# Per-pair weighted buffers for the mixture sum, a Pool-private accumulator, and reordered work around the third and fourth batches

A Trainium2 kernel in raw Bass, reviewed for correctness before it was run.

## The reference

~~~python
import numpy as np
import jax
import jax.numpy as jnp
def _softmax(x, axis=-1):
    return jax.nn.softmax(x, axis=axis)
def _gelu(x):
    return jax.nn.gelu(x, approximate=True)
def _silu(x):
    return jax.nn.silu(x)
def _sigmoid(x):
    return jax.nn.sigmoid(x)
def _layernorm(x, axis=-1, eps=1e-05):
    m = jnp.mean(x, axis=axis, keepdims=True)
    v = jnp.var(x, axis=axis, keepdims=True)
    return (x - m) / jnp.sqrt(v + eps)
def _scatter_add(tgt, idx, src, axis=0):
    return tgt.at[idx].add(src)
def _segment_sum(src, seg, n):
    return jax.ops.segment_sum(src, seg, n)
kernel_name = 'mk_vit_tower_d1_tok_img256_r4_cb7ea9'
def setup_inputs(seed: int=0):
    np.random.seed(seed)
    _w = jnp.asarray
    def _rec_inputs():
        import jax
        import jax.numpy as jnp
        _rk = jax.random.key(seed)
        x = -7.10856e-05 + 0.999911 * jax.random.normal(jax.random.fold_in(_rk, 1), (4, 64, 128, 64), jnp.float32)
        return x
    x = _rec_inputs()
    def _L0_tok_setup():
        import jax, jax.numpy as jnp
        import numpy as np
        PATCH_LEN = 16
        STRIDE = 8
        PAD = 8
        key = jax.random.key(seed)
        k1, k2 = jax.random.split(key)
        x = jax.random.normal(k1, (32, 64, 128, 64), dtype=jnp.float32)
        in_feat = 64 * (PATCH_LEN // 2 + 1) * 2
        W = jax.random.normal(k2, (64, in_feat), dtype=jnp.float32) * 0.02
        return {'x': x, 'W': W}
    _L0_tok_all = _L0_tok_setup()
    _L0_tok_in = {k: v for k, v in _L0_tok_all.items() if k in ('W',)}
    del _L0_tok_all
    def _L0_attn_setup():
        import jax, jax.numpy as jnp
        import numpy as np
        GROUPS = 64
        EPS = 1e-05
        DIM = 64
        SEQ = 256
        BATCH = 1
        def _group_norm(y, weight, bias):
            g = y.reshape(y.shape[:-1] + (GROUPS, -1))
            mean = g.mean(axis=-1, keepdims=True)
            var = g.var(axis=-1, keepdims=True)
            g = (g - mean) * jax.lax.rsqrt(var + EPS)
            return g.reshape(y.shape) * weight + bias
        def gate_loop_operator(k, v, q, a):
            kv = (k[..., :, None] * v[..., None, :]).astype(a.dtype)
            aa = a[..., :, None]
            def binop(e_i, e_j):
                a_i, kv_i = e_i
                a_j, kv_j = e_j
                return (a_j * a_i, a_j * kv_i + kv_j)
            _, y = jax.lax.associative_scan(binop, (aa, kv), axis=1)
            y = jnp.real(y).astype(k.dtype)
            return jnp.einsum('bld,blde->ble', q, y)
        key = jax.random.key(seed)
        ks = jax.random.split(key, 7)
        ortho = jax.nn.initializers.orthogonal()
        return {'x': jax.random.normal(ks[0], (BATCH, SEQ, DIM), jnp.float32), 'wq': ortho(ks[1], (DIM, DIM), jnp.float32), 'wk': ortho(ks[2], (DIM, DIM), jnp.float32), 'wv': ortho(ks[3], (DIM, DIM), jnp.float32), 'wa': ortho(ks[4], (DIM, 2 * DIM), jnp.float32), 'wg': ortho(ks[5], (DIM, DIM), jnp.float32), 'wo': ortho(ks[6], (DIM, DIM), jnp.float32), 'gn_weight': jnp.ones((DIM,), jnp.float32), 'gn_bias': jnp.zeros((DIM,), jnp.float32), 'bias': jnp.zeros((DIM,), jnp.float32)}
    _L0_attn_all = _L0_attn_setup()
    _L0_attn_in = {k: v for k, v in _L0_attn_all.items() if k in ('wq', 'wk', 'wv', 'wa', 'wg', 'wo', 'gn_weight', 'gn_bias', 'bias')}
    del _L0_attn_all
    def _L0_ffn_setup():
        import jax, jax.numpy as jnp
        import numpy as np
        B, T, D, H, E = (16, 1024, 64, 128, 8)
        key = jax.random.key(seed)
        ks = jax.random.split(key, 5)
        x = jax.random.normal(ks[0], (B, T, D), dtype=jnp.float32)
        gate_w = jax.random.normal(ks[1], (D, E), dtype=jnp.float32) * 0.02
        gate_b = jnp.zeros((E,), dtype=jnp.float32)
        W1 = jax.random.normal(ks[2], (E, D, H), dtype=jnp.float32) * 0.02
        b1 = jnp.zeros((E, H), dtype=jnp.float32)
        W2 = jax.random.normal(ks[3], (E, H, D), dtype=jnp.float32) * 0.02
        b2 = jnp.zeros((E, D), dtype=jnp.float32)
        return {'x': x, 'gate_w': gate_w, 'gate_b': gate_b, 'W1': W1, 'b1': b1, 'W2': W2, 'b2': b2}
    _L0_ffn_all = _L0_ffn_setup()
    _L0_ffn_in = {k: v for k, v in _L0_ffn_all.items() if k in ('gate_w', 'gate_b', 'W1', 'b1', 'W2', 'b2')}
    del _L0_ffn_all
    return {'x': x, 'L0_tok_W': _L0_tok_in['W'], 'L0_attn_wq': _L0_attn_in['wq'], 'L0_attn_wk': _L0_attn_in['wk'], 'L0_attn_wv': _L0_attn_in['wv'], 'L0_attn_wa': _L0_attn_in['wa'], 'L0_attn_wg': _L0_attn_in['wg'], 'L0_attn_wo': _L0_attn_in['wo'], 'L0_attn_gn_weight': _L0_attn_in['gn_weight'], 'L0_attn_gn_bias': _L0_attn_in['gn_bias'], 'L0_attn_bias': _L0_attn_in['bias'], 'L0_ffn_gate_w': _L0_ffn_in['gate_w'], 'L0_ffn_gate_b': _L0_ffn_in['gate_b'], 'L0_ffn_W1': _L0_ffn_in['W1'], 'L0_ffn_b1': _L0_ffn_in['b1'], 'L0_ffn_W2': _L0_ffn_in['W2'], 'L0_ffn_b2': _L0_ffn_in['b2']}
def reference(x, L0_tok_W, L0_attn_wq, L0_attn_wk, L0_attn_wv, L0_attn_wa, L0_attn_wg, L0_attn_wo, L0_attn_gn_weight, L0_attn_gn_bias, L0_attn_bias, L0_ffn_gate_w, L0_ffn_gate_b, L0_ffn_W1, L0_ffn_b1, L0_ffn_W2, L0_ffn_b2):
    import jax
    import jax.numpy as jnp
    def _L0_tok_ref(x, W):
        import jax, jax.numpy as jnp
        import numpy as np
        PATCH_LEN = 16
        STRIDE = 8
        PAD = 8
        B, C, T, V = x.shape
        xp = jnp.pad(x, ((0, 0), (0, 0), (0, PAD), (0, 0)), mode='edge')
        Tp = T + PAD
        N = (Tp - PATCH_LEN) // STRIDE + 1
        idx = jnp.arange(N)[:, None] * STRIDE + jnp.arange(PATCH_LEN)[None, :]
        patches = xp[:, :, idx, :]
        patches = jnp.transpose(patches, (0, 4, 2, 3, 1))
        xf = jnp.fft.rfft(patches, axis=-2, norm='ortho')
        F = xf.shape[-2]
        x_real = xf.real.reshape(B, V, N, F * C)
        x_imag = xf.imag.reshape(B, V, N, F * C)
        x_emb = jnp.concatenate([x_real, x_imag], axis=-1)
        x_emb = x_emb @ W.T
        return x_emb.reshape(B, V * N, -1)
    def _L0_attn_ref(x, wq, wk, wv, wa, wg, wo, gn_weight, gn_bias, bias):
        import jax, jax.numpy as jnp
        import numpy as np
        GROUPS = 64
        EPS = 1e-05
        DIM = 64
        SEQ = 256
        BATCH = 1
        def _group_norm(y, weight, bias):
            g = y.reshape(y.shape[:-1] + (GROUPS, -1))
            mean = g.mean(axis=-1, keepdims=True)
            var = g.var(axis=-1, keepdims=True)
            g = (g - mean) * jax.lax.rsqrt(var + EPS)
            return g.reshape(y.shape) * weight + bias
        def gate_loop_operator(k, v, q, a):
            kv = (k[..., :, None] * v[..., None, :]).astype(a.dtype)
            aa = a[..., :, None]
            def binop(e_i, e_j):
                a_i, kv_i = e_i
                a_j, kv_j = e_j
                return (a_j * a_i, a_j * kv_i + kv_j)
            _, y = jax.lax.associative_scan(binop, (aa, kv), axis=1)
            y = jnp.real(y).astype(k.dtype)
            return jnp.einsum('bld,blde->ble', q, y)
        q = x @ wq
        k = x @ wk
        v = x @ wv
        g = x @ wg
        a = (x @ wa).astype(jnp.float32)
        a_real, a_imag = jnp.split(a, 2, axis=-1)
        a_complex = jax.nn.sigmoid(a_real) * jnp.exp(1j * a_imag)
        y = gate_loop_operator(k, v, q, a_complex)
        y = _group_norm(y, gn_weight, gn_bias)
        y = y * jax.nn.silu(g)
        return y @ wo + bias
    def _L0_ffn_ref(x, gate_w, gate_b, W1, b1, W2, b2):
        import jax, jax.numpy as jnp
        import numpy as np
        B, T, D, H, E = (16, 1024, 64, 128, 8)
        Bb, Tt, Dd = x.shape
        Ee = gate_w.shape[1]
        xf = x.reshape(-1, Dd)
        N = xf.shape[0]
        logits = xf @ gate_w + gate_b
        probs = jax.nn.softmax(logits, axis=-1)
        top2_vals, top2_idx = jax.lax.top_k(probs, 2)
        cw = jnp.zeros((N, Ee), dtype=xf.dtype).at[jnp.arange(N)[:, None], top2_idx].add(top2_vals)
        def step(acc, params):
            w1, bb1, w2, bb2, we = params
            h = jax.nn.gelu(xf @ w1 + bb1, approximate=False)
            y = h @ w2 + bb2
            return (acc + we[:, None] * y, None)
        out, _ = jax.lax.scan(step, jnp.zeros_like(xf), (W1, b1, W2, b2, cw.T))
        return out.reshape(Bb, Tt, Dd)
    h = _L0_tok_ref(x, L0_tok_W)
    h = h + _L0_attn_ref(_layernorm(h, axis=-1), L0_attn_wq, L0_attn_wk, L0_attn_wv, L0_attn_wa, L0_attn_wg, L0_attn_wo, L0_attn_gn_weight, L0_attn_gn_bias, L0_attn_bias)
    h = h + _L0_ffn_ref(_layernorm(h, axis=-1), L0_ffn_gate_w, L0_ffn_gate_b, L0_ffn_W1, L0_ffn_b1, L0_ffn_W2, L0_ffn_b2)
    return h
_drawn_inputs = setup_inputs
def setup_inputs(seed=0):
    import zlib
    import numpy as np
    out = dict(_drawn_inputs(seed))
    spreads = {'L0_attn_gn_weight': (1.0, 0.2),
     'L0_attn_gn_bias': (0.0, 0.1),
     'L0_attn_bias': (0.0, 0.1),
     'L0_ffn_gate_b': (0.0, 0.1),
     'L0_ffn_b1': (0.0, 0.8),
     'L0_ffn_b2': (0.0, 0.1)}
    factors = {'L0_ffn_W1': 6.915, 'L0_ffn_W2': 5.901}
    for name, (base, spread) in spreads.items():
        noise = np.random.default_rng([zlib.crc32(name.encode()), seed]).standard_normal(out[name].shape)
        drawn = base * np.exp(spread * noise) if base else spread * noise
        out[name] = jnp.asarray(drawn.astype(out[name].dtype))
    for name, factor in factors.items():
        out[name] = (out[name] * factor).astype(out[name].dtype)
    return out
~~~

## The kernel before

This version passed the check below.

Parts that the change does not touch are left out, as marked.

~~~python
from contextlib import ExitStack
import concourse.bass as bass
from concourse import mybir
ALU = mybir.AluOpType
ACT = mybir.ActivationFunctionType
F32 = mybir.dt.float32
F32R = mybir.dt.float32r
BF16 = mybir.dt.bfloat16
AX_X = mybir.AxisListType.X
B, C, T, V = 4, 64, 128, 64
WIN, HOP = 16, 8
NF = WIN // 2 + 1
G = 2 * NF
NWIN = T // HOP
D = 64
E, H = 8, 128
EPS = 1e-5
P = 128
DLO = 4
DHI = D // DLO
NG = 8
NCH = 2 * B
CH = 512
PAIRS = E // 2
WARM = 11
RS = 2
def vit_layer(nc, x, W, wg, wo, gn_bias, attn_bias, gate_w, gate_b, W1, b1, W2, b2, dft, ident, center, rank, out):
    ctx = ExitStack()
    with ctx:
        def sb(name, shape, dt=F32):
            return ctx.enter_context(nc.sbuf_tensor(name, shape, dt))
        def sem(name):
            return ctx.enter_context(nc.semaphore(name))
# ... lines 34 to 54 left out
        b1_sb = sb("b1_sb", [P, E])
        b2_sb = sb("b2_sb", [P, PAIRS])
        expo = sb("expo", [P, NG])
        hT_sb = sb("hT_sb", [P, CH])
        h_sb = sb("h_sb", [P, NG, D])
        hb_sb = sb("hb_sb", [P, NG, D])
        g_sb = sb("g_sb", [P, NG * D])
        th_sb = sb("th_sb", [P, NG * D])
        s_sb = sb("s_sb", [P, NG * D])
        sT_sb = sb("sT_sb", [P, CH])
        st1 = sb("st1", [P, NG, 6])
        st2 = sb("st2", [P, NG, 6])
        sm1 = sb("sm1", [P, 6, NG])
        sm2 = sb("sm2", [P, 6, NG])
        h2_all = sb("h2_all", [P, NCH * 4, D])
        xc_sb = sb("xc_sb", [P, NG, D])
        xn_sb = sb("xn_sb", [P, NG, D])
        split_sb = sb("split_sb", [P, NG, RS, D])
        xT_all = sb("xT_all", [P, NCH * CH], F32R)
        lz = sb("lz", [P, 6, 2 * NG, E])
        lm = sb("lm", [P, 7, 2 * NG])
        table_sb = sb("table_sb", [P, 1])
        cw = sb("cw", [P, 2 * NG, E])
        cwT_all = sb("cwT_all", [E, NCH * CH])
        act_sb = sb("act_sb", [P, 4, CH])
        cwb_sb = sb("cwb_sb", [P, PAIRS, CH])
        yw_sb = sb("yw_sb", [P, 2, CH])
        acc_sb = sb("acc_sb", [P, CH])
        fin_sb = sb("fin_sb", [P, CH])
        y_sb = sb("y_sb", [P, 4, D])
        o_sb = sb("o_sb", [P, 4, D])
        bank = [ctx.enter_context(nc.psum_tensor(f"bank{i}", [P, 512], F32)) for i in range(8)]
        HP_PS, GP_PS, ST_PS, WO_PS, LG_PS = (bank[i] for i in (1, 2, 3, 4, 7))
        XT_PS = [bank[5], bank[6]]
        W_EFF_PS = [HP_PS, GP_PS]
        HT_PS = [bank[0], bank[6], bank[0], bank[0]]
        GATE_PS = [GP_PS] * 3 + [bank[6]]
        A_EARLY, A_LATE = [bank[0], bank[1], bank[0], bank[1]], [bank[4], bank[5], bank[0], bank[1]]
        LAST_Y_PS, FOLD_PS = [bank[6], bank[5]], [bank[7], bank[4]]
        CT_PS, Y_PS, OT_EARLY, OT_LATE = bank[2], [bank[3], bank[6]], bank[4], bank[7]
        x_first = [sem(f"x_first_{b}") for b in range(2)]
        x_ld = [sem(f"x_ld_{par}") for par in range(2)]
        w_ld, id_ld, wg_ld, wo_ld, bias_ld, vec_ld, w1_ld, w2_ld = (
            sem(n) for n in "w_ld id_ld wg_ld wo_ld bias_ld vec_ld w1_ld w2_ld".split())
        warm_set, zeroed = sem("warm_set"), sem("zeroed")
        weff_mm, weff_ready, wgc_mm, wgc_ready = (sem(n) for n in "weff_mm weff_ready wgc_mm wgc_ready".split())
        wo_ready, gw_ready, w1_ready = (sem(n) for n in "wo_ready gw_ready w1_ready".split())
        tok_done, hT_ready, hp_done, hg_done, h_ready, var1, rstd1, g_ready, tanh_done = (
# ... lines 103 to 105 left out
        xt_done, xT_ready, lg_done, z_ready, exp_done, cw_ready, ct_done, cwT_ready = (
            sem(n) for n in "xt_done xT_ready lg_done z_ready exp_done cw_ready ct_done cwT_ready".split())
        cwb_ld = [sem(f"cwb_ld_{k}") for k in range(PAIRS)]
        mm1_done, gelu_done, mm2_done, weighted, added, ot_done, y1_done, y_ready, out_st = (
            sem(n) for n in "mm1_done gelu_done mm2_done weighted added ot_done y1_done y_ready out_st".split())
        fold_ready, last_mm2, last_weighted, last_added, folded = (
            sem(n) for n in "fold_ready last_mm2 last_weighted last_added folded".split())
        dve_step = sem("dve_step")
        def grp(ap):
            return ap.rearrange("p (j h d) -> p j h d", j=4, h=2)
        def is_first(c):
            return isinstance(c, int) and c == 0
        def move_w_eff(copy, n):
            for hop in range(2):
                src = W_EFF_PS[n][:, 0:256].rearrange("c (h l k s) -> c k s h l", h=8, l=DLO, k=2)[:, hop, :, :, :]
                dst = w_eff[:, hop, :, :].rearrange("c s (m h l) -> c m s h l", l=DLO, m=2)[:, n, :, :, :]
                copy(dst, src).then_inc(weff_ready, 1)
        block = ctx.enter_context(nc.Block())
        @block.sync
        def _(sp):
# ... lines 126 to 148 left out
            for b in (2, 3):
# ... lines 150 to 152 left out
                if b == 2:
                    sp.dma_start(gate_b_b[:, :], gate_b.rearrange("(o e) -> o e", o=1).to_broadcast([P, E])).then_inc(vec_ld, 16)
                    sp.dma_start(rank_b[:, :], rank.to_broadcast([P, E])).then_inc(vec_ld, 16)
                    sp.dma_start(b1_sb[:, :], b1.rearrange("e h -> h e"), allow_slow_non_contiguous=True).then_inc(vec_ld, 16)
                    b2v = b2.rearrange("(k i) d -> i d k", i=2)
                    for i in range(2):
                        sp.dma_start(gw_raw[64 * i:64 * i + 64, :], gate_w).then_inc(vec_ld, 16)
                        sp.dma_start(b2_sb[64 * i:64 * i + 64, :], b2v[i], allow_slow_non_contiguous=True).then_inc(vec_ld, 16)
                    sp.dma_start(w2_sb[:, :, :], W2.rearrange("e h d -> h e d")).then_inc(w2_ld, 16)
            ov = out.rearrange("b (v h k j) d -> b h k v j d", h=2, k=2, j=4)
            def load_cwb(c, k):
                if k == 0:
                    sp.wait_ge(cwT_ready, c + 1)
                if c:
                    sp.wait_ge(weighted, PAIRS * (c - 1) + k + 1)
                for i in range(2):
                    e = 2 * k + i
                    sp.dma_start(cwb_sb[64 * i:64 * i + 64, k, :],
                                 cwT_all[e:e + 1, None, c * CH:(c + 1) * CH].to_broadcast([1, D, CH])
                                 ).then_inc(cwb_ld[k], 16)
            def store(b, hi, ready):
# ... lines 174 to 176 left out
            for c in range(NCH):
                for k in range(PAIRS):
                    load_cwb(c, k)
                    if k == 1 and c > 1:
                        store((c - 2) // 2, (c - 2) % 2, c - 1)
            store(B - 1, 0, NCH - 1)
            store(B - 1, 1, NCH + 1)
            sp.wait_ge(out_st, 32 * NCH)
        @block.gpsimd
        def _(pool):
            for t in (wg_bd, wo_bd):
                nc.gpsimd.memset(t[:, :], 0.0).then_inc(zeroed, 1)
            nc.gpsimd.memset(expo[:, :], -0.5).then_inc(zeroed, 1)
            pool.wait_ge(zeroed, 3)
            pool.wait_ge(id_ld, 16)
            nc.gpsimd.tensor_tensor(fold_sb[:, :], ident_sb[:, 0:D], ident_sb[:, D:P], ALU.add).then_inc(fold_ready, 1)
            pool.wait_ge(bias_ld, 16)
            def add_bias(b):
                pool.wait_ge(h_ready, b + 1)
                if b:
                    pool.wait_ge(h2_ready, b)
                nc.gpsimd.tensor_tensor(hb_sb[:, :, :], h_sb[:, :, :], bias_b[:, None, :].to_broadcast([P, NG, D]),
                                        ALU.add).then_inc(hb_ready, 1)
            def rsqrt(sm, ready, done, b):
                pool.wait_ge(ready, b + 1)
                nc.gpsimd.tensor_tensor(sm[:, 5, :], sm[:, 4, :], expo[:, :], ALU.pow).then_inc(done, 1)
            def low_part(b):
                pool.wait_ge(xn_ready, b + 1)
                pool.wait_ge(xh_ready, b + 1)
                nc.gpsimd.tensor_tensor(split_sb[:, :, 1, :], xn_sb[:, :, :], split_sb[:, :, 0, :], ALU.subtract
                                        ).then_inc(xl_ready, 1)
            def accumulate(c, k):
                pool.wait_ge(weighted, PAIRS * c + k + 1)
                dst = acc_sb if k < PAIRS - 1 else fin_sb
                if k > 1:
                    pool.wait_ge(added, 3 * c + k - 1)
                if k == PAIRS - 1 and not is_first(c):
                    pool.wait_ge(ot_done, c)
                nc.gpsimd.tensor_tensor(dst[:, :], yw_sb[:, k % 2, :], acc_sb[:, :], ALU.add).then_inc(added, 1)
            for b in range(3):
                if b:
                    rsqrt(sm2, var2, rstd2, b - 1)
                rsqrt(sm1, var1, rstd1, b)
                if b:
                    low_part(b - 1)
                add_bias(b)
            rsqrt(sm1, var1, rstd1, 3)
            rsqrt(sm2, var2, rstd2, 2)
            add_bias(3)
            accumulate(0, 1)
            low_part(2)
            accumulate(0, 2)
            accumulate(0, 3)
            rsqrt(sm2, var2, rstd2, 3)
            accumulate(1, 1)
            low_part(3)
            accumulate(1, 2)
            accumulate(1, 3)
            for c in range(2, 4):
                for k in range(1, PAIRS):
                    accumulate(c, k)
            accumulate(4, 1)
            with pool.Fori(5, NCH) as c:
                accumulate(c - 1, 2)
                accumulate(c - 1, 3)
                accumulate(c, 1)
        @block.scalar
        def _(act):
            act.dma_start(dft_sb[:, :, :].rearrange("k h n -> k (h n)"), dft).then_inc(w_ld, 16)
            act.dma_start(center_sb[:, :], center).then_inc(wg_ld, 16)
            act.wait_ge(zeroed, 3)
            for hi in range(2):
# ... lines 249 to 268 left out
            def evac_sT(b):
                act.wait_ge(st_done, b + 1)
                if b:
                    act.wait_ge(wo_done, b)
                nc.scalar.activation(sT_sb[:, :], (WO_PS if b == 3 else ST_PS)[:, :], ACT.Copy).then_inc(sT_ready, 1)
            def high_part(b):
                act.wait_ge(xn_ready, b + 1)
# ... lines 276 to 278 left out
            def evac_xT(b, half):
                act.wait_ge(xt_done, 2 * b + half + 1)
                c = 2 * b + half
                nc.scalar.activation(xT_all[:, c * CH:(c + 1) * CH], XT_PS[0 if b >= 2 else half][:, :], ACT.Copy
                                     ).then_inc(xT_ready, 1)
            def exp(g0, n, count):
                act.wait_ge(z_ready, count)
                nc.scalar.activation(lz[:, 2, g0:g0 + n, :], lz[:, 1, g0:g0 + n, :], ACT.Exp).then_inc(exp_done, 1)
            def evac_cwT(c):
                act.wait_ge(ct_done, c + 1)
                nc.scalar.activation(cwT_all[:, c * CH:(c + 1) * CH], CT_PS[0:E, :], ACT.Copy
                                     ).then_inc(cwT_ready, 1)
            def moe(c, k, A):
                p = PAIRS * c + k
                for i in range(2):
                    e = 2 * k + i
                    act.wait_ge(mm1_done, E * c + e + 1)
                    if i == 0 and not (is_first(c) and k < 2):
                        act.wait_ge(mm2_done, p - 1)
                    nc.scalar.activation(act_sb[:, e % 4, :], A[e % 4][:, :], ACT.Gelu, bias=b1_sb[:, e:e + 1]
# ... lines 299 to 310 left out
            evac_h(2)
            evac_xT(0, 1)
            high_part(1)
            exp(0, NG, 1)
            tanh(2)
            evac_hT(3)
            evac_xT(1, 0)
            evac_xT(1, 1)
            evac_sT(2)
            evac_h(3)
            exp(NG, NG, 2)
            act.wait_ge(vec_ld, 16 * 7)
            nc.scalar.activation(table_sb[:, :], b1_sb[:, 0:1], ACT.Gelu)
            moe(0, 0, A_EARLY)
            evac_cwT(0)
            moe(0, 1, A_EARLY)
            evac_cwT(1)
            tanh(3)
            moe(0, 2, A_EARLY)
            moe(0, 3, A_EARLY)
            evac_sT(3)
            high_part(2)
            moe(1, 0, A_EARLY)
            evac_xT(2, 0)
            moe(1, 1, A_EARLY)
            evac_xT(2, 1)
            moe(1, 2, A_EARLY)
            moe(1, 3, A_EARLY)
            evac_cwT(2)
            high_part(3)
            moe(2, 0, A_EARLY)
            moe(2, 1, A_EARLY)
            evac_xT(3, 0)
            evac_cwT(3)
            moe(2, 2, A_EARLY)
            evac_xT(3, 1)
            moe(2, 3, A_EARLY)
            moe(3, 0, A_LATE)
            exp(0, 2 * NG, 3)
            moe(3, 1, A_LATE)
            moe(3, 2, A_LATE)
            evac_cwT(4)
            moe(3, 3, A_LATE)
            evac_cwT(5)
            moe(4, 0, A_LATE)
            moe(4, 1, A_LATE)
            evac_cwT(6)
            moe(4, 2, A_LATE)
            moe(4, 3, A_LATE)
            evac_cwT(7)
            with act.Fori(5, NCH) as c:
                for k in range(PAIRS):
                    moe(c, k, A_LATE)
        @block.vector
        def _(dve):
# ... lines 366 to 392 left out
            def combine(st, sm, done, mean):
                dve.wait_ge(dve_step, steps[0])
                me, m2e, mo, m2o = (st[:, :, k] for k in (1, 2, 4, 5))
                nc.vector.tensor_tensor(sm[:, 1, :], m2e, m2o, ALU.add).then_inc(dve_step, 1)
                if mean:
                    nc.vector.tensor_tensor(sm[:, 2, :], me, mo, ALU.add).then_inc(dve_step, 1)
                nc.vector.tensor_tensor(sm[:, 0, :], me, mo, ALU.subtract).then_inc(dve_step, 1)
                steps[0] += 3 if mean else 2
                dve.wait_ge(dve_step, steps[0])
                link(nc.vector.tensor_tensor(sm[:, 3, :], sm[:, 0, :], sm[:, 0, :], ALU.mult))
                link(nc.vector.scalar_tensor_tensor(sm[:, 0, :], sm[:, 3, :], D / 4.0, sm[:, 1, :], ALU.mult, ALU.add))
                nc.vector.tensor_scalar(sm[:, 4, :], sm[:, 0, :], 1.0 / D, EPS, ALU.mult, ALU.add).then_inc(done, 1)
                if mean:
                    nc.vector.tensor_scalar(sm[:, 3, :], sm[:, 2, :], 0.5, None, ALU.mult).then_inc(dve_step, 1)
# ... lines 407 to 411 left out
            def scale_g(b):
                dve.wait_ge(rstd1, b + 1)
                dve.wait_ge(hg_done, b + 1)
                nc.vector.tensor_tensor(g_sb[:, :].rearrange("p (g d) -> p g d", g=NG),
                                        GATE_PS[b][:, :].rearrange("p (g d) -> p g d", g=NG),
                                        sm1[:, 5, :, None].to_broadcast([P, NG, D]), ALU.mult).then_inc(g_ready, 1)
            def silu(b):
                dve.wait_ge(tanh_done, b + 1)
                if b:
                    dve.wait_ge(st_done, b)
                nc.vector.scalar_tensor_tensor(s_sb[:, :], th_sb[:, :], 1.0, g_sb[:, :], ALU.add, ALU.mult
                                               ).then_inc(s_ready, 1)
            def residual(b):
                dve.wait_ge(wo_done, b + 1)
                dve.wait_ge(hb_ready, b + 1)
                nc.vector.tensor_tensor(h2_all[:, 8 * b:8 * b + 8, :].rearrange("p (h j) d -> p j h d", h=2),
                                        grp(WO_PS[:, :]), grp(hb_sb[:, :, :].rearrange("p g d -> p (g d)")),
                                        ALU.add).then_inc(h2_ready, 1)
            def ln2_moments(b):
                dve.wait_ge(h2_ready, b + 1)
                moments(h2_all[:, 8 * b:8 * b + 8, :], st2)
            def ln2_combine():
                combine(st2, sm2, var2, True)
            def ln2_center(b):
                dve.wait_ge(dve_step, steps[0])
# ... lines 437 to 445 left out
            def logits(g0, n, count):
                dve.wait_ge(lg_done, count)
                lg = LG_PS[:, 16 * g0:16 * (g0 + n)].rearrange("p (g k e) -> p g k e", g=n, k=2)
                gs, bc = slice(g0, g0 + n), [P, n, E]
                link(nc.vector.tensor_tensor(lz[:, 0, gs, :], lg[:, :, 0, :], gate_b_b[:, None, :].to_broadcast(bc), ALU.add))
                link(nc.vector.tensor_tensor(lz[:, 3, gs, :], lg[:, :, 1, :], lz[:, 0, gs, :], ALU.add))
                link(nc.vector.tensor_reduce(lm[:, 0, gs], lz[:, 3, gs, :], AX_X, ALU.max))
                nc.vector.tensor_tensor(lz[:, 1, gs, :], lz[:, 3, gs, :], lm[:, 0, gs, None].to_broadcast(bc),
                                        ALU.subtract).then_inc(z_ready, 1)
            def route_first(g0, n, count):
# ... lines 456 to 458 left out
                link(nc.vector.scalar_tensor_tensor(key, z, 0.0, rank_b[:, None, :].to_broadcast(bc), ALU.is_equal, ALU.mult))
                link(nc.vector.tensor_reduce(lm[:, 3, gs], key, AX_X, ALU.max))
                link(nc.vector.tensor_tensor(hot1, key, lm[:, 3, gs, None].to_broadcast(bc), ALU.is_equal))
                dve.wait_ge(exp_done, count)
                link(nc.vector.tensor_reduce(lm[:, 1, gs], ex, AX_X, ALU.add))
                link(nc.vector.reciprocal(lm[:, 2, gs], lm[:, 1, gs]))
            def route_second(g0, n):
                gs, bc = slice(g0, g0 + n), [P, n, E]
                ex, key, hot1, rest = (lz[:, k, gs, :] for k in (2, 3, 4, 5))
                link(nc.vector.scalar_tensor_tensor(rest, hot1, -2.0, ex, ALU.mult, ALU.add))
                link(nc.vector.tensor_reduce(lm[:, 4, gs], rest, AX_X, ALU.max))
                link(nc.vector.tensor_tensor(key, rest, lm[:, 4, gs, None].to_broadcast(bc), ALU.is_equal))
                link(nc.vector.tensor_tensor(key, key, rank_b[:, None, :].to_broadcast(bc), ALU.mult))
                link(nc.vector.tensor_reduce(lm[:, 5, gs], key, AX_X, ALU.max))
                link(nc.vector.tensor_tensor(rest, key, lm[:, 5, gs, None].to_broadcast(bc), ALU.is_equal))
            def route_weights(g0, n, ct):
                gs, bc = slice(g0, g0 + n), [P, n, E]
                ex, key, hot1, hot2 = (lz[:, k, gs, :] for k in (2, 3, 4, 5))
                link(nc.vector.tensor_tensor(key, hot1, hot2, ALU.add))
                link(nc.vector.tensor_tensor(key, ex, key, ALU.mult))
                if ct:
                    dve.wait_ge(ct_done, ct)
                nc.vector.tensor_tensor(cw[:, gs, :], key, lm[:, 2, gs, None].to_broadcast(bc), ALU.mult
                                        ).then_inc(cw_ready, 1)
            def weigh(c, k):
                p = PAIRS * c + k
                dve.wait_ge(mm2_done, p + 1)
                dve.wait_ge(cwb_ld[k], 32 * (c + 1))
                if k == 0:
                    if not is_first(c):
                        dve.wait_ge(added, 3 * c)
                elif not (is_first(c) and k < 3):
                    if k == 3:
                        dve.wait_ge(added, 3 * c + 1)
                    else:
                        dve.wait_ge(added, 3 * c)
                nc.vector.scalar_tensor_tensor((acc_sb[:, :] if k == 0 else yw_sb[:, k % 2, :]), Y_PS[k % 2][:, :],
                                               b2_sb[:, k:k + 1], cwb_sb[:, k, :], ALU.add, ALU.mult
                                               ).then_inc(weighted, 1)
            def finish(c, OT_PS):
                dve.wait_ge(ot_done, c + 1)
                ot = OT_PS[:, :].rearrange("p (j k d) -> p j k d", j=4, k=2)
                nc.vector.tensor_tensor(y_sb[:, :, :], ot[:, :, 0, :], h2_all[:, bass.ts(c, 4), :], ALU.add
                                        ).then_inc(y1_done, 1)
                dve.wait_ge(y1_done, c + 1)
                if not is_first(c):
                    dve.wait_ge(out_st, 32 * c)
                nc.vector.tensor_tensor(o_sb[:, :, :], ot[:, :, 1, :], y_sb[:, :, :], ALU.add).then_inc(y_ready, 1)
            for b in range(3):
                if b:
                    residual(b - 1)
                    ln2_moments(b - 1)
                    ln2_combine()
                ln1_stats(b)
                if b:
                    ln2_center(b - 1)
                    ln2_scale(b - 1)
                if b == 2:
                    logits(0, NG, 1)
                scale_g(b)
                silu(b)
                if b < 2:
                    prep_w1(b)
                if b == 1:
                    prep_gate()
            route_first(0, NG, 1)
            route_second(0, NG)
            logits(NG, NG, 2)
            route_weights(0, NG, 0)
            ln1_stats(3)
            residual(2)
            ln2_moments(2)
            scale_g(3)
            weigh(0, 0)
            ln2_combine()
            silu(3)
            ln2_center(2)
            weigh(0, 1)
            ln2_scale(2)
            weigh(0, 2)
            route_first(NG, NG, 2)
            weigh(0, 3)
            route_second(NG, NG)
            residual(3)
            weigh(1, 0)
            ln2_moments(3)
            ln2_combine()
            weigh(1, 1)
            route_weights(NG, NG, 2)
            ln2_center(3)
            ln2_scale(3)
            finish(0, OT_EARLY)
            weigh(1, 2)
            weigh(1, 3)
            weigh(2, 0)
            weigh(2, 1)
            finish(1, OT_EARLY)
# ... lines 556 to 563 left out
            weigh(3, 1)
            route_first(NG, NG, 3)
            weigh(3, 2)
            route_second(NG, NG)
            weigh(3, 3)
            route_weights(NG, NG, 4)
            weigh(4, 0)
            weigh(4, 1)
            finish(3, OT_LATE)
            weigh(4, 2)
            with dve.Fori(5, NCH) as c:
                weigh(c - 1, 3)
                weigh(c, 0)
                weigh(c, 1)
                finish(c - 1, OT_LATE)
                weigh(c, 2)
            dve.wait_ge(added, 3 * (NCH - 1) + 1)
            dve.wait_ge(cwb_ld[PAIRS - 1], 32 * NCH)
            for half in range(2):
                cols = slice(256 * half, 256 * half + 256)
                dve.wait_ge(last_mm2, half + 1)
                nc.vector.scalar_tensor_tensor(yw_sb[:, 1, cols], LAST_Y_PS[half][:, cols], b2_sb[:, PAIRS - 1:PAIRS],
                                               cwb_sb[:, PAIRS - 1, cols], ALU.add, ALU.mult).then_inc(last_weighted, 1)
            dve.wait_ge(weighted, PAIRS * NCH - 1)
            dve.wait_ge(ot_done, NCH - 1)
            nc.vector.tensor_tensor(fin_sb[:, :], yw_sb[:, 0, :], acc_sb[:, :], ALU.add).then_inc(last_added, 1)
            dve.wait_ge(out_st, 32 * (NCH - 1))
            for half in range(2):
                js = slice(2 * half, 2 * half + 2)
                dve.wait_ge(folded, half + 1)
                nc.vector.tensor_tensor(o_sb[:, js, :], FOLD_PS[half][:, 0:2 * D].rearrange("p (j d) -> p j d", j=2),
                                        h2_all[:, 4 * (NCH - 1) + 2 * half:4 * (NCH - 1) + 2 * half + 2, :], ALU.add
                                        ).then_inc(y_ready, 1)
        @block.tensor
        def _(pe):
            mm = nc.tensor.matmul
            pe.wait_ge(warm_set, 1)
            def keep_warm(n, size=512):
                for _ in range(n):
                    mm(bank[7][:, 0:size], warm[:, 0:P], warm[:, 0:size], start=True, stop=True, skip_group_check=True)
            keep_warm(WARM)
            pe.wait_ge(w_ld, 16 * 3)
            for h in range(DHI):
                for half in range(2):
                    ins = mm(W_EFF_PS[h // 8][64 * half:64 * half + 64, 32 * (h % 8):32 * (h % 8) + 32],
                             w_rows[:, h, :], dft_sb[:, half, :], start=h % 8 == 0, stop=h % 8 == 7, skip_group_check=True)
                if h % 8 == 7:
                    ins.then_inc(weff_mm, 1)
            pe.wait_ge(wg_ld, 16 * 3)
            mm(ST_PS[:, 0:P], center_sb[:, :], wg_bd[:, :], start=True, stop=True).then_inc(wgc_mm, 1)
            def tokenize(b, parts=range(8)):
                if b < 2:
                    pe.wait_ge(x_first[b], 16 * 4)
                elif parts[0] == 0:
                    pe.wait_ge(x_ld[b % 2], 32 + 64)
                    pe.wait_ge(hT_ready, b)
                for part in parts:
                    s, hop = part // 2, part % 2
                    if b < 2 and part == 4:
                        pe.wait_ge(x_ld[b], 32)
                    for hi in range(2):
# ... lines 625 to 637 left out
            def project_g(b):
# ... lines 639 to 642 left out
                for jj in range(4):
                    ins = mm(GATE_PS[b][:, P * jj:P * jj + P], hT_sb[:, P * jj:P * jj + P], wgc_bd[:, :],
                             start=jj == 0, stop=jj == 3, skip_group_check=True)
                ins.then_inc(hg_done, 1)
            def transpose_s(b):
# ... lines 648 to 652 left out
                for jj in range(4):
                    ins = nc.tensor.transpose((WO_PS if b == 3 else ST_PS)[:, P * jj:P * jj + P],
                                              s_sb[:, P * jj:P * jj + P], ident_sb[:, :])
                ins.then_inc(st_done, 1)
            def project_o(b):
# ... lines 658 to 660 left out
                for jj in range(4):
                    ins = mm(WO_PS[:, P * jj:P * jj + P], sT_sb[:, P * jj:P * jj + P], wo_bd[:, :],
                             start=jj == 0, stop=jj == 3, skip_group_check=True)
                ins.then_inc(wo_done, 1)
            def transpose_x(b, half):
                pe.wait_ge(xl_ready, b + 1)
                pe.wait_ge(xh_ready, b + 1)
                if b >= 2:
                    pe.wait_ge(xT_ready, 2 * b + half)
                elif b:
                    pe.wait_ge(xT_ready, half + 1)
                for j in range(4):
                    ins = nc.tensor.transpose(XT_PS[0 if b >= 2 else half][:, P * j:P * j + P],
                                              split_sb[:, 4 * half + j, :, :].rearrange("p k d -> p (k d)"), ident_sb[:, :])
                ins.then_inc(xt_done, 1)
# ... lines 676 to 694 left out
            def hidden(c, e, A):
# ... lines 696 to 701 left out
                else:
                    pe.wait_ge(gelu_done, n - (1 if A is A_EARLY else 3))
                if isinstance(c, int) and c == 3 and e == 0:
                    pe.wait_ge(y_ready, 2)
                    pe.wait_ge(xT_ready, NCH)
                xs = xT_all[:, bass.ts(c, CH)]
                mm(A[e % 4][:, :], w1_hi[:, e, :], xs, start=True, stop=False)
                mm(A[e % 4][:, :], w1_lo[:, e, :], xs, start=False, stop=True).then_inc(mm1_done, 1)
            def project_pair(c, k):
                p = PAIRS * c + k
                if is_first(c) and k < 2:
                    if k == 0:
                        pe.wait_ge(w2_ld, 16)
                        pe.wait_ge(sT_ready, 3)
                        pe.wait_ge(xT_ready, 4)
                    else:
                        pe.wait_ge(g_ready, B)
                else:
                    pe.wait_ge(weighted, p - 1)
                pe.wait_ge(gelu_done, 2 * p + 2)
                for i in range(2):
                    e = 2 * k + i
                    ins = mm(Y_PS[k % 2][64 * i:64 * i + 64, :], w2_sb[:, e, :], act_sb[:, e % 4, :], start=True, stop=True)
                ins.then_inc(mm2_done, 1)
            def transpose_out(c, OT_PS):
                pe.wait_ge(added, 3 * c + 3)
                if is_first(c):
                    pe.wait_ge(h2_ready, B)
                else:
                    pe.wait_ge(y_ready, c)
                if OT_PS is OT_LATE and isinstance(c, int):
                    pe.wait_ge(z_ready, 3)
                for jj in range(4):
                    ins = nc.tensor.transpose(OT_PS[:, P * jj:P * jj + P], fin_sb[:, P * jj:P * jj + P], ident_sb[:, :])
                ins.then_inc(ot_done, 1)
            def moe(c, k, A):
                hidden(c, 2 * k, A)
                hidden(c, 2 * k + 1, A)
                if k:
                    project_pair(c, k - 1)
                else:
                    project_pair(c - 1, PAIRS - 1)
            keep_warm(1)
            pe.wait_ge(weff_ready, 4)
# ... lines 746 to 764 left out
            project_g(2)
            pe.wait_ge(gw_ready, 1)
            gate_logits(0)
            tokenize(3)
            transpose_x(1, 0)
            transpose_x(1, 1)
            transpose_s(2)
            transpose_h(3)
            gate_logits(1)
            project_o(2)
            project_g(3)
            hidden(0, 0, A_EARLY)
            hidden(0, 1, A_EARLY)
            transpose_cw(0)
            moe(0, 1, A_EARLY)
            transpose_cw(1)
            moe(0, 2, A_EARLY)
            moe(0, 3, A_EARLY)
            transpose_s(3)
            moe(1, 0, A_EARLY)
            project_o(3)
            transpose_x(2, 0)
            moe(1, 1, A_EARLY)
            transpose_x(2, 1)
            moe(1, 2, A_EARLY)
            transpose_out(0, OT_EARLY)
            moe(1, 3, A_EARLY)
            transpose_cw(2)
            gate_logits(2)
            moe(2, 0, A_EARLY)
            moe(2, 1, A_EARLY)
            transpose_x(3, 0)
            transpose_cw(3)
            moe(2, 2, A_EARLY)
            transpose_out(1, OT_EARLY)
            transpose_x(3, 1)
            moe(2, 3, A_EARLY)
            gate_logits(3)
            moe(3, 0, A_LATE)
            moe(3, 1, A_LATE)
            transpose_out(2, OT_LATE)
            moe(3, 2, A_LATE)
            transpose_cw(4)
            moe(3, 3, A_LATE)
            transpose_cw(5)
            moe(4, 0, A_LATE)
            moe(4, 1, A_LATE)
            transpose_cw(6)
# ... lines 813 to 816 left out
            with pe.Fori(5, NCH) as c:
                moe(c, 0, A_LATE)
                moe(c, 1, A_LATE)
                moe(c, 2, A_LATE)
                transpose_out(c - 1, OT_LATE)
                moe(c, 3, A_LATE)
            pe.wait_ge(weighted, PAIRS * NCH - 2)
            pe.wait_ge(gelu_done, E * NCH)
            for half in range(2):
                cols = slice(256 * half, 256 * half + 256)
                for i in range(2):
                    e = E - 2 + i
                    ins = mm(LAST_Y_PS[half][64 * i:64 * i + 64, cols], w2_sb[:, e, :], act_sb[:, e % 4, cols],
                             start=True, stop=True)
                ins.then_inc(last_mm2, 1)
            pe.wait_ge(fold_ready, 1)
            pe.wait_ge(y_ready, NCH - 1)
            def fold(half, src, first):
                for j in range(2):
                    ins = mm(FOLD_PS[half][:, D * j:D * j + D], src[:, 256 * half + P * j:256 * half + P * j + P],
                             fold_sb[:, :], start=first and j == 0, stop=not first and j == 1, skip_group_check=True)
                return ins
            for half in range(2):
                pe.wait_ge(last_weighted, half + 1)
                fold(half, yw_sb[:, 1, :], True)
            pe.wait_ge(last_added, 1)
            for half in range(2):
                fold(half, fin_sb, False).then_inc(folded, 1)
_INS = {"x": "x", "W": "L0_tok_W", "wg": "L0_attn_wg", "wo": "L0_attn_wo", "gn_bias": "L0_attn_gn_bias",
        "attn_bias": "L0_attn_bias", "gate_w": "L0_ffn_gate_w", "gate_b": "L0_ffn_gate_b", "W1": "L0_ffn_W1",
        "b1": "L0_ffn_b1", "W2": "L0_ffn_W2", "b2": "L0_ffn_b2"}
def _constants(np):
    f, p = np.arange(NF)[:, None], np.arange(WIN)[None, :]
    angle = 2.0 * np.pi * ((f * p) % WIN) / WIN
    table = np.concatenate([np.cos(angle), -np.sin(angle)]) / np.sqrt(WIN)
    half = np.eye(2)
    return {
        "dft": np.ascontiguousarray(np.kron(np.eye(DLO), table).reshape(DLO * G, DLO, 2, 2, 4).transpose(0, 3, 1, 2, 4)
                                    ).reshape(DLO * G, DLO * WIN).astype(np.float32),
        "ident": np.eye(P, dtype=np.float32),
        "center": np.kron(half, np.eye(D) - 1.0 / D).astype(np.float32),
        "rank": (E - np.arange(E, dtype=np.float32))[None, :],
    }
def kernel(**inputs):
    import numpy as np
    import concourse.bacc as bacc
# ... lines 863 to 867 left out
    for name, a in data.items():
        arrays[f"in_{name}"] = a
        args[name] = nc.dram_tensor(f"in_{name}", a.shape, mybir.dt.from_np(a.dtype), kind="ExternalInput").ap()
    out = nc.dram_tensor("out", (B, V * NWIN, D), F32, kind="ExternalOutput").ap()
# ... lines 872 to 875 left out
~~~

## The change

Each of the four expert pairs gets its own slot of `yw_sb`, so VectorE no longer writes `acc_sb` and no longer waits for the Pool engine to finish the previous chunk before weighing the next. Pool forms the sum as slot 0 plus slot 1, then slot 2, then slot 3 into `fin_sb`. A slot is refilled once the add that read it one chunk earlier has completed. `silu(3)`, `low_part(2)`, `high_part(2)`, the two halves of `evac_xT(2, ·)` and `transpose_x(2, ·)` are moved so that engines wait less on each other in the early chunks.

~~~diff
--- before.py
+++ after.py
@@ -77,9 +77,9 @@
         cw = sb("cw", [P, 2 * NG, E])
         cwT_all = sb("cwT_all", [E, NCH * CH])
         act_sb = sb("act_sb", [P, 4, CH])
         cwb_sb = sb("cwb_sb", [P, PAIRS, CH])
-        yw_sb = sb("yw_sb", [P, 2, CH])
+        yw_sb = sb("yw_sb", [P, PAIRS, CH])
         acc_sb = sb("acc_sb", [P, CH])
         fin_sb = sb("fin_sb", [P, CH])
         y_sb = sb("y_sb", [P, 4, D])
         o_sb = sb("o_sb", [P, 4, D])
@@ -211,9 +211,10 @@
                 if k > 1:
                     pool.wait_ge(added, 3 * c + k - 1)
                 if k == PAIRS - 1 and not is_first(c):
                     pool.wait_ge(ot_done, c)
-                nc.gpsimd.tensor_tensor(dst[:, :], yw_sb[:, k % 2, :], acc_sb[:, :], ALU.add).then_inc(added, 1)
+                so_far = yw_sb[:, 0, :] if k == 1 else acc_sb[:, :]
+                nc.gpsimd.tensor_tensor(dst[:, :], yw_sb[:, k, :], so_far, ALU.add).then_inc(added, 1)
             for b in range(3):
                 if b:
                     rsqrt(sm2, var2, rstd2, b - 1)
                 rsqrt(sm1, var1, rstd1, b)
@@ -222,10 +223,10 @@
                 add_bias(b)
             rsqrt(sm1, var1, rstd1, 3)
             rsqrt(sm2, var2, rstd2, 2)
             add_bias(3)
+            low_part(2)
             accumulate(0, 1)
-            low_part(2)
             accumulate(0, 2)
             accumulate(0, 3)
             rsqrt(sm2, var2, rstd2, 3)
             accumulate(1, 1)
@@ -328,14 +329,14 @@
             tanh(3)
             moe(0, 2, A_EARLY)
             moe(0, 3, A_EARLY)
             evac_sT(3)
+            moe(1, 0, A_EARLY)
             high_part(2)
-            moe(1, 0, A_EARLY)
+            moe(1, 1, A_EARLY)
             evac_xT(2, 0)
-            moe(1, 1, A_EARLY)
+            moe(1, 2, A_EARLY)
             evac_xT(2, 1)
-            moe(1, 2, A_EARLY)
             moe(1, 3, A_EARLY)
             evac_cwT(2)
             high_part(3)
             moe(2, 0, A_EARLY)
@@ -483,17 +484,11 @@
             def weigh(c, k):
                 p = PAIRS * c + k
                 dve.wait_ge(mm2_done, p + 1)
                 dve.wait_ge(cwb_ld[k], 32 * (c + 1))
-                if k == 0:
-                    if not is_first(c):
-                        dve.wait_ge(added, 3 * c)
-                elif not (is_first(c) and k < 3):
-                    if k == 3:
-                        dve.wait_ge(added, 3 * c + 1)
-                    else:
-                        dve.wait_ge(added, 3 * c)
-                nc.vector.scalar_tensor_tensor((acc_sb[:, :] if k == 0 else yw_sb[:, k % 2, :]), Y_PS[k % 2][:, :],
+                if not is_first(c):
+                    dve.wait_ge(added, 3 * (c - 1) + max(k, 1))
+                nc.vector.scalar_tensor_tensor(yw_sb[:, k, :], Y_PS[k % 2][:, :],
                                                b2_sb[:, k:k + 1], cwb_sb[:, k, :], ALU.add, ALU.mult
                                                ).then_inc(weighted, 1)
             def finish(c, OT_PS):
                 dve.wait_ge(ot_done, c + 1)
@@ -528,11 +523,11 @@
             ln1_stats(3)
             residual(2)
             ln2_moments(2)
             scale_g(3)
+            silu(3)
             weigh(0, 0)
             ln2_combine()
-            silu(3)
             ln2_center(2)
             weigh(0, 1)
             ln2_scale(2)
             weigh(0, 2)
@@ -581,13 +576,13 @@
             dve.wait_ge(cwb_ld[PAIRS - 1], 32 * NCH)
             for half in range(2):
                 cols = slice(256 * half, 256 * half + 256)
                 dve.wait_ge(last_mm2, half + 1)
-                nc.vector.scalar_tensor_tensor(yw_sb[:, 1, cols], LAST_Y_PS[half][:, cols], b2_sb[:, PAIRS - 1:PAIRS],
+                nc.vector.scalar_tensor_tensor(yw_sb[:, PAIRS - 1, cols], LAST_Y_PS[half][:, cols], b2_sb[:, PAIRS - 1:PAIRS],
                                                cwb_sb[:, PAIRS - 1, cols], ALU.add, ALU.mult).then_inc(last_weighted, 1)
             dve.wait_ge(weighted, PAIRS * NCH - 1)
             dve.wait_ge(ot_done, NCH - 1)
-            nc.vector.tensor_tensor(fin_sb[:, :], yw_sb[:, 0, :], acc_sb[:, :], ALU.add).then_inc(last_added, 1)
+            nc.vector.tensor_tensor(fin_sb[:, :], yw_sb[:, PAIRS - 2, :], acc_sb[:, :], ALU.add).then_inc(last_added, 1)
             dve.wait_ge(out_st, 32 * (NCH - 1))
             for half in range(2):
                 js = slice(2 * half, 2 * half + 2)
                 dve.wait_ge(folded, half + 1)
@@ -782,13 +777,13 @@
             moe(0, 3, A_EARLY)
             transpose_s(3)
             moe(1, 0, A_EARLY)
             project_o(3)
+            moe(1, 1, A_EARLY)
             transpose_x(2, 0)
-            moe(1, 1, A_EARLY)
-            transpose_x(2, 1)
             moe(1, 2, A_EARLY)
             transpose_out(0, OT_EARLY)
+            transpose_x(2, 1)
             moe(1, 3, A_EARLY)
             transpose_cw(2)
             gate_logits(2)
             moe(2, 0, A_EARLY)
@@ -837,9 +832,9 @@
                              fold_sb[:, :], start=first and j == 0, stop=not first and j == 1, skip_group_check=True)
                 return ins
             for half in range(2):
                 pe.wait_ge(last_weighted, half + 1)
-                fold(half, yw_sb[:, 1, :], True)
+                fold(half, yw_sb[:, PAIRS - 1, :], True)
             pe.wait_ge(last_added, 1)
             for half in range(2):
                 fold(half, fin_sb, False).then_inc(folded, 1)
 _INS = {"x": "x", "W": "L0_tok_W", "wg": "L0_attn_wg", "wo": "L0_attn_wo", "gn_bias": "L0_attn_gn_bias",
~~~

## The check

The check is the build for the chip, then a run in the instruction-level simulator with its race detector on. The run must end, and the outputs must be finite and agree with the reference within bounds. The ways it can end:

A. it passes
B. a data race: two accesses to the same memory (SBUF, PSUM or DRAM) that nothing orders, a PSUM bank conflict among them
C. a semaphore race: a wait that different increments can meet, or an increment or clear that is not ordered with a wait and can change what the wait sees
D. deadlock or hang: instructions wait on each other for ever, whether the build finds the cycle, the simulator stops, or the run times out
E. NaN or inf turns up in an output or on the way
F. wrong values: finite, but they differ from the reference by more than the check allows
G. a read of memory that was never written or still holds another tile's data, or an access out of bounds
H. the build refuses the kernel: no space, an operand or instruction that the hardware rules do not allow, or a check of the builder such as low-precision accumulation
I. the chip stops the program with an error

## The review, before the run

**Slots of `yw_sb`.** VectorE writes slot k in `weigh(c, k)` and Pool reads it in `accumulate`.
- Write before read: Pool waits `weighted >= 4c+k+1`. For k=1 that is 4c+2, which covers slots 0 and 1.
- Read before the next write: `dve.wait_ge(added, 3 * (c - 1) + max(k, 1))`. Slot 0 is read by add 1 and slot k by add k, so the counts 3c-2, 3c-2, 3c-1, 3c are exact.
- In the loop, `weigh(c - 1, 3)` at c=5 waits 12, which is the end of chunk 3. Chunk 0 needs no wait.

**`acc_sb`, the least trusted place.** Only Pool writes it now.
- The reads in adds 2 and 3 are covered by `pool.wait_ge(added, 3 * c + k - 1)`.
- `accumulate(c, 1)` overwrites `acc_sb` while `accumulate(c-1, 3)` is its last reader.
- Formerly `weigh(c, 0)` waited `added >= 3c`, which ordered the two. Now `accumulate(c, 1)` waits only `weighted >= 4c+2`, and `weigh(c, 1)` needs only `added >= 3c-2`.
- - `transpose_out(c-1)` waits for `added >= 3c`, but it comes after `project_pair(c, 1)` on TensorE, and `finish(0)` comes after `weigh(1, 1)` on VectorE. No semaphore closes the gap.
- What remains is program order on one engine. It is a write after a read, lane for lane, so each Q7 core finishes its own 16 partitions first. The Trainium skill's GPSIMD Engine Reference describes the hazard as reading partitions that another core wrote, which is not this case.
- The kernel already relies on same-engine order for overwrites: `keep_warm` rewrites bank 7 with no wait. That is TensorE, so it is only partial evidence. A detector that wants a semaphore for every same-engine conflict would report this pair.

**Tail.** Pool ends with `accumulate(7, 1)`, which is added=22. VectorE waits `3 * (NCH - 1) + 1` = 22 before refilling slot 3, last read by add 21. It forms `fin_sb` from slot `PAIRS - 2` and `acc_sb`. The fold reads slot `PAIRS - 1`. Indices and waits agree.

**Deadlock, over the moved work.**
- `silu(3)` before `weigh(0, 0)` needs `tanh(3)`, which on ScalarE follows `moe(0, 1)` and `evac_cwT(1)`. TensorE reaches `transpose_cw(1)` past `project_pair(0, 0)`, which has no `weighted` wait. No cycle.
- `low_part(2)` before `accumulate(0, 1)` needs `ln2_scale(2)`, after `weigh(0, 1)`, and `high_part(2)`, after `moe(1, 0)`. Chunk 0 weighs wait on no `added`. `moe(1, 0)` needs mm2_done 3, hence only weighted 1.
- `weigh(1, 0)` waits added 1, which follows.
- `transpose_x(2, 0)` now follows TensorE `moe(1, 1)`, and `evac_xT(2, 0)` follows ScalarE `moe(1, 1)`. Its mm1_done 12 and mm2_done 4 come first.
- `transpose_out(0)` needs added 3 and h2_ready 4. `residual(3)` needs `project_o(3)` and `add_bias(3)`, both earlier. `transpose_x(2, 1)` then needs xT_ready 5, already given.
- Every changed `weigh` wait is weaker than before.

**PSUM.**
- `project_pair` keeps `weighted >= p-1` for the two `Y_PS` banks.
- `project_pair(0, 1)` keeps `g_ready >= B` for bank 6, and `scale_g(3)` still precedes `silu(3)`.
- Bank 5 is guarded by `xT_ready`, and bank 4 before `transpose_out(0)` by h2_ready 4.

**`s_sb`, `g_sb`.** `silu(3)` waits tanh_done 4, which implies g_ready 4, and st_done 3. This is safe.

**Space, shapes, numerics.** `yw_sb` grows by 4 KiB per partition, which is modest beside the declarations shown. Operands are [128, 512] fp32 starting at partition 0. The addition order is unchanged, and every slot is written before it is read.

**Semaphores.** `added` comes from Pool alone and `weighted` from VectorE alone, each in order. The moved code does not change the totals.

A 0.56, B 0.36, C 0.01, D 0.03, E 0.005, F 0.015, G 0.005, H 0.01, I 0.005

Forecast: A

## The result

The version failed with a data race.

~~~text
RaceCondition: Single-core race (core 0)
WRITE(acc_sb) without proper synchronization with prior op READ(acc_sb) which is Pool instruction #26, but this WRITE is only synchronized with Pool instructions through #25.
Prior Instruction I-267 :  PL TensorTensor wait:S[added]>=2 out=[dt.float32@fin_sb_set:[[512, 128], [1, 512]]] in=[dt.float32@yw_sb_set+1536:[[2048, 128], [1, 512]], dt.float32@acc_sb_set:[[512, 128], [1, 512]]] op=AluOpType.add  update:S[added]++1
Current Instruction I-271 :  PL TensorTensor wait:S[weighted]>=6 out=[dt.float32@acc_sb_set:[[512, 128], [1, 512]]] in=[dt.float32@yw_sb_set+512:[[2048, 128], [1, 512]], dt.float32@yw_sb_set:[[2048, 128], [1, 512]]] op=AluOpType.add  update:S[added]++1
~~~

## The repair

A later version passed the same check. Against the failing version:

~~~diff
--- before.py
+++ after.py
@@ -202,19 +202,19 @@
                 nc.gpsimd.tensor_tensor(sm[:, 5, :], sm[:, 4, :], expo[:, :], ALU.pow).then_inc(done, 1)
             def low_part(b):
                 pool.wait_ge(xn_ready, b + 1)
                 pool.wait_ge(xh_ready, b + 1)
                 nc.gpsimd.tensor_tensor(split_sb[:, :, 1, :], xn_sb[:, :, :], split_sb[:, :, 0, :], ALU.subtract
                                         ).then_inc(xl_ready, 1)
             def accumulate(c, k):
                 pool.wait_ge(weighted, PAIRS * c + k + 1)
                 dst = acc_sb if k < PAIRS - 1 else fin_sb
-                if k > 1:
+                if not (is_first(c) and k == 1):
                     pool.wait_ge(added, 3 * c + k - 1)
                 if k == PAIRS - 1 and not is_first(c):
                     pool.wait_ge(ot_done, c)
                 so_far = yw_sb[:, 0, :] if k == 1 else acc_sb[:, :]
                 nc.gpsimd.tensor_tensor(dst[:, :], yw_sb[:, k, :], so_far, ALU.add).then_inc(added, 1)
             for b in range(3):
                 if b:
                     rsqrt(sm2, var2, rstd2, b - 1)
                 rsqrt(sm1, var1, rstd1, b)
~~~

## Why

**The fault.** The change makes Pool the only writer of `acc_sb`. It removes the waits in `weigh` that ordered a chunk's first write of `acc_sb` after the previous chunk's last read; for chunk 1 no other semaphore path takes their place.

The tool names both ends. The prior instruction waits `S[added]>=2`, reads `yw_sb_set+1536` (slot 3, since 3 × 512 = 1536) and `acc_sb`, and writes `fin_sb`. That is `accumulate(0, 3)`, whose wait is 3·0 + 3 − 1 = 2.

The current instruction waits `S[weighted]>=6`, reads slots 1 and 0, and writes `acc_sb`. That is `accumulate(1, 1)`, whose wait is 4·1 + 1 + 1 = 6. Both are on Pool, with only `rsqrt(sm2, var2, rstd2, 3)` between them in code order.

**What the current instruction can know.** The increment `added` = 3 marks the end of `accumulate(0, 3)`.

- Its own wait, `pool.wait_ge(weighted, PAIRS * c + k + 1)`, proves that `weigh(1, 1)` is done.
- `weigh(1, 1)` and `weigh(1, 0)` both wait `3 * (c - 1) + max(k, 1)` = 1, so this path proves only `added` = 1.
- `accumulate(0, 3)` itself waited for `added` = 2, so Pool already knows that `accumulate(0, 2)` is done.
- For k = 1 the guard `if k > 1:` skips the wait on `added`.
- `transpose_out(0, OT_EARLY)` does wait for `added` = 3, but TensorE reaches it after `project_pair(1, 1)`, so it is not part of what led to `weighted` = 6.

The proof therefore stops at `added` = 2, one add short. This agrees with "through #25" against a prior "#26". The message does not say how Pool instructions are numbered, so identifying #25 with `accumulate(0, 2)` is not settled.

**Why the earlier version passed this pair.** There `weigh(c, 0)` wrote `acc_sb` and waited `dve.wait_ge(added, 3 * c)`. For c = 1 that is 3. `weighted` ≥ 6 comes after that wait, so Pool's next write of `acc_sb` was ordered after `accumulate(0, 3)`, by way of VectorE. The weaker wait in the new `weigh` is correct for the `yw_sb` slots, but for chunk 1 nothing took over the second job of the old one.

**The repair.** One line changes: `if k > 1:` becomes `if not (is_first(c) and k == 1):`. For k > 1 nothing changes. For k = 1 and c ≥ 1 Pool now waits `added >= 3 * c`, which is the completion of `accumulate(c - 1, 3)`. For c = 1 that is 3, exactly the missing increment.

The same line covers `accumulate(4, 1)` (12) and `accumulate(c, 1)` in the loop (15 at c = 5). `accumulate(0, 1)` stays exempt because no add precedes it.

The wait cannot deadlock: only Pool increments `added`, and the 3c increments come from adds that stand earlier in Pool's own code. It is a real order on completion, so it cures the missing order and does not merely hide it from the check. VectorE keeps its weaker waits, so the extra freedom that the slots give it remains.

The repair leaves the moved `silu(3)`, `low_part(2)`, `high_part(2)`, `evac_xT` and `transpose_x` calls as they were. With them in place the repaired version passed, so their order was not the fault.

**Not settled.** The detector reported one pair. By the code shown, chunk 2 and the loop's chunks 5 to 7 have the same pattern, but no message shows them. Chunk 3 does not: `transpose_out(2, OT_LATE)`, which waits for `added` = 9, stands before `project_pair(3, 1)` on TensorE. For chunk 4 the TensorE lines that would decide it are left out.

## On a chip

Probably only the checker objects. By the Trainium skill's "GPSIMD Engine Reference", each Q7 core starts the next instruction only when it has finished its own share, and the hazard given there is reading partitions that a different core wrote. Here each core overwrites what it alone read, one instruction later at the nearest; the failing version was not run on a chip.

## The review in hindsight

The review found the exact pair, showed that "No semaphore closes the gap", and even wrote that a detector wanting a semaphore "would report this pair". Its account of the TensorE order holds for chunk 1 but is too wide: at chunk 3 `transpose_out(2, OT_LATE)` comes before `project_pair(3, 1)`. It then forecast A, with B at 0.36.

"What remains is program order on one engine" is true of the reported pair; the step that went wrong is the argument built on it. That argument answered whether silicon would corrupt the data, while the check runs a race detector that counts proven completions. The forecast then leaned, without evidence from Pool, on this detector accepting program order there for a write after a read.

The support offered was `keep_warm`, which concerns repeated TensorE writes to one bank. That says nothing of a Pool write over a Pool read, and the review itself called it partial.

The diff held a better sign. Under the old waits this overwrite of `acc_sb` had a semaphore order, through `dve.wait_ge(added, 3 * c)`; the change deleted it without a substitute. No passing code shown relied on Pool program order for such a pair.

The slot counts, the tail and the deadlock tracing all stand: the repaired version passed with those lines unchanged.

## What to carry to other kernels

When a change adds buffers and weakens a wait, list every buffer that the old wait ordered, including those it covered only through another engine, and find a new order for each. Program order on one engine is not always enough for this race detector: on Pool, a write after an earlier instruction's read of the same tensor was reported without a completion wait. Once a conflict with no semaphore path has been found, ask what the check accepts separately from what the chip would do. When such a gap is closed with a wait on the engine's own completion semaphore, check that the count reaches the last conflicting access and that the increments up to that count all come earlier in the engine's own code.
